# A change to a kernel

A Trainium2 kernel in raw Bass. Each change is traced through the code before it is run; then its result is given, and at the end why.

## The inputs

From the reference program:

~~~python
kernel_name = 'mk_gnn_preln_d2_gnn_r8_8ed162'
~~~

The reference program's inputs, by name, type and shape:

~~~text
x: float32 [12500, 32]
src: int32 [412500]
dst: int32 [412500]
edge_attr_4: float32 [412500, 4]
edge_attr_8: float32 [412500, 8]
L0_gnn_W: float32 [64, 32]
L0_gnn_b: float32 [32]
L1_gnn_W1: float32 [8, 64]
L1_gnn_b1: float32 [64]
L1_gnn_W2: float32 [64, 64]
L1_gnn_b2: float32 [64]
L1_gnn_W3: float32 [64, 256]
L1_gnn_b3: float32 [256]
L1_gnn_Ws: float32 [8, 8]
L1_gnn_Wv: float32 [8, 8]
~~~

## The kernel

This version passes the check below.

~~~python
import concourse.bass as bass
from concourse import mybir
from contextlib import ExitStack
N = 12500
E = 412500
F = 32
MUL = 8
HR = 64
NB = 8
NTP = 4 * MUL * MUL
EPS = 1e-5
P = 128
C = 12
CHUNK = P * C
S = -(-E // CHUNK)
TWICE = S * CHUNK - E
MASKED = TWICE // C
assert TWICE % C == 0 and S % 2 == 1
PAIRS = C // 2
W = 56
NWIN = -(-N // W)
NPAD = N + W
GRP = 4
NG = C // GRP
B = MUL * MUL
TW = 7 * B
NP = 125
NJ = N // NP
QB = P // F
NQ = NJ // QB
JB = 15
JC = 16
K_ID, K_IOTA, K_COMB, K_THR = 0, P, P + W, P + W + 2 * F
K_ALL = K_THR + NWIN
def constants():
    import numpy as np
    k = np.zeros((P, K_ALL), np.float32)
    k[:, K_ID:K_ID + P] = np.eye(P)
    k[:, K_IOTA:K_IOTA + W] = np.arange(W)
    scale = 1.0 / np.sqrt(2.0 * MUL) / np.sqrt(16.0)
    for w in range(MUL):
        for i in range(3):
            col = K_COMB + F + MUL + w * 3 + i
            if i > 0:
                k[(i - 1) * MUL + w, col] = scale
            k[(3 + i) * MUL + w, col] = scale
        for u in range(MUL):
            k[w * MUL + u, K_COMB + w] = scale
            k[B + w * MUL + u, K_COMB + w] = scale / np.sqrt(3.0)
            k[B + w * MUL + u, K_COMB + F + MUL + w * 3] = scale
    k[:, K_THR:] = np.arange(1, NWIN + 1) * W
    return k
def walk(eng, passes, step, at_start, at_end=None):
    even, odd = (S + 1) // 2, S // 2
    with eng.Fori(0, passes) as r:
        at_start(r)
        step(r=r, n=r * S, s=0, slot=0, use=r * even, then=r * odd)
        step(r=r, n=r * S + 1, s=1, slot=1, use=r * odd, then=r * even + 1)
        with eng.Fori(0, (S - 3) // 2) as i:
            step(r=r, n=r * S + i * 2 + 2, s=i * 2 + 2, slot=0, use=r * even + i + 1, then=r * odd + i + 1)
            step(r=r, n=r * S + i * 2 + 3, s=i * 2 + 3, slot=1, use=r * odd + i + 1, then=r * even + i + 2)
        step(r=r, n=r * S + (S - 1), s=S - 1, slot=0, use=r * even + (even - 1), then=None)
        if at_end is not None:
            at_end(r)
def is_early(s):
    return isinstance(s, int) and s < 2
def is_last(s):
    return isinstance(s, int) and s == S - 1
def edges_of(s, a):
    if isinstance(s, int):
        rows = a[min(s * CHUNK, E - CHUNK):min(s * CHUNK, E - CHUNK) + CHUNK]
    else:
        rows = a[bass.ds(s * CHUNK, CHUNK)]
    if len(rows.shape) == 1:
        return rows.rearrange("(p c) -> p c", c=C)
    return rows.rearrange("(p c) k -> p (c k)", c=C)
def gnn(nc, x, src, dst, ea4, ea8, w0, b0, w1, b1, w2, b2, w3, b3, ws, wv, consts, out):
    f32, i32 = mybir.dt.float32, mybir.dt.int32
    ALU, ACT, AX = mybir.AluOpType, mybir.ActivationFunctionType, mybir.AxisListType
    with ExitStack() as ctx:
        ctx.enter_context(nc.allow_non_contiguous_dma(reason="the small weights and tables, once"))
        def sb(name, shape, dt=f32):
            return ctx.enter_context(nc.sbuf_tensor(name, shape, dt))
        def sem(name):
            return ctx.enter_context(nc.semaphore(name))
        nodes = sb("nodes", [P, 2 * NJ * F])
        x_sb = nodes[:, 0:NJ * F].rearrange("p (j f) -> p j f", f=F)
        h_sb = nodes[:, NJ * F:].rearrange("p (j f) -> p j f", f=F)
        lin_sb = sb("lin_sb", [P, NJ, F])
        work = sb("work", [P, C * TW])
        stat = sb("stat", [P, 3, NJ])
        rcount = sb("rcount", [P, NJ])
        hT = sb("hT", [P, 2, NP])
        agg_t = sb("agg_t", [P, NPAD])
        agg_m = sb("agg_m", [P, NPAD])
        dst_all = agg_t[:, 0:3 * CHUNK].bitcast(i32).rearrange("p (q e) -> p q e", q=3)
        low = sb("low", [P, 3])
        span = sb("span", [P, 3])
        base0 = sb("base0", [P, S])
        base = sb("base", [P, S])
        base_at = sb("base_at", [1, S], i32)
        span_row = sb("span_row", [1, 3 * P])
        over = sb("over", [1, NWIN])
        widest = sb("widest", [1, 2])
        npass = sb("npass", [1, 1], i32)
        src_sb = sb("src_sb", [P, 2, C], i32)
        dst_sb = sb("dst_sb", [P, 2, C], i32)
        sh_sb = sb("sh_sb", [P, 2, C, 4])
        rad_sb = sb("rad_sb", [P, 2, C * NB])
        local = sb("local", [P, C])
        onehot = sb("onehot", [P, 2, C, W])
        rows = sb("rows", [P, 2, C, 2 * F])
        shared = sb("shared", [P, 2 * C * 2 * 3 * MUL + C * 3 * MUL])
        act1 = shared[:, 0:PAIRS * P].rearrange("p (a q e) -> p a q e", a=2, q=3)
        radT = shared[0:C * NB, PAIRS * P:PAIRS * P + P]
        n_coef = 2 * C * 3 * MUL
        coef = shared[:, 0:n_coef].rearrange("p (a c g u) -> p a c g u", a=2, c=C, g=3)
        coef_v = shared[:, n_coef:2 * n_coef].rearrange("p (a c i u) -> p a c i u", a=2, c=C, i=3)
        dots = shared[:, 2 * n_coef:].rearrange("p (c u i) -> p c u i", c=C, i=3)
        hidden = sb("hidden", [P, 2, C * P])
        act2 = hidden[:, :, 0:PAIRS * P]
        act2_1 = hidden[0:HR + 1]
        prod = [t[:, 0:C * TW].rearrange("p (c k) -> p c k", c=C) for t in (work, nodes)]
        k_sb = sb("k_sb", [P, K_ALL])
        ident = k_sb[:, K_ID:K_ID + P]
        w_self0 = sb("w_self0", [P, P])
        w_self1 = sb("w_self1", [P, P])
        w_mean = sb("w_mean", [P, F + 1])
        bias0 = sb("bias0", [P, F])
        w1_sb = sb("w1_sb", [C * NB, PAIRS, P])
        w2_sb = sb("w2_sb", [P, P])
        lin_flat = lin_sb[:].rearrange("p j f -> p (j f)")
        w3_raw = lin_flat[0:HR + 1, 0:NTP]
        w3_sb = sb("w3_sb", [HR + 1, NTP])
        b1_sb = sb("b1_sb", [P, 1])
        b2_sb = sb("b2_sb", [P, 1])
        ps = ctx.enter_context(nc.psum_tensor("ps", [P, 8, 512], f32))
        PS_IN, PS_H = 6, 7
        PS_M, PS_T = 6, 7
        h_dram = [nc.dram_tensor(f"h{k}_dram", [N, F], f32, kind="Internal").ap() for k in range(2)]
        act2_dram = nc.dram_tensor("act2_dram", [S, HR, PAIRS, 2, P], f32, kind="Internal").ap()
        low_dram = nc.dram_tensor("low_dram", [3 * P], f32, kind="Internal").ap()
        span_dram = nc.dram_tensor("span_dram", [3 * P], f32, kind="Internal").ap()
        zeroed, zeroed2 = sem("zeroed"), sem("zeroed2")
        x_in, k_in, weights_in, dst_in = sem("x_in"), sem("k_in"), sem("weights_in"), sem("dst_in")
        prep, ones = sem("prep"), sem("ones")
        spans, spans_out, spans_in = sem("spans"), sem("spans_out"), sem("spans_in")
        tables = sem("tables")
        norm, squared, rooted = sem("norm"), sem("squared"), sem("rooted")
        h_ready, h_out = sem("h_ready"), sem("h_out")
        turned, hT_ready, self_ready, self_used = sem("turned"), sem("hT_ready"), sem("self_ready"), sem("self_used")
        summed, node_step, out_ready, out_sent = sem("summed"), sem("node_step"), sem("out_ready"), sem("out_sent")
        pool_go = sem("pool_go")
        class Layer:
            def __init__(self, k):
                self.start = sem(f"start{k}")
                self.src_in = [sem(f"src_in{k}{a}") for a in range(2)]
                self.dst_in = [sem(f"dst_in{k}{a}") for a in range(2)]
                self.rad_in = [sem(f"rad_in{k}{a}") for a in range(2)]
                self.rows_in = [sem(f"rows_in{k}{a}") for a in range(2)]
                self.based = sem(f"based{k}")
                self.masked = sem(f"masked{k}")
                self.onehot = sem(f"onehot{k}")
                self.scattered = sem(f"scattered{k}")
                self.added = sem(f"added{k}")
                self.tick = sem(f"tick{k}")
                self.shifted = sem(f"shifted{k}")
        L0, L1 = Layer(0), Layer(1)
        turned_in, radT_done = sem("turned_in"), sem("radT_done")
        hid1, act1_done, hid2, act2_done = sem("hid1"), sem("act1_done"), sem("hid2"), sem("act2_done")
        scaled, dotted, coef_done = sem("scaled"), sem("dotted"), sem("coef_done")
        act2_out = [sem(f"act2_out{a}") for a in range(2)]
        act2_in = [sem(f"act2_in{a}") for a in range(2)]
        tpw, prod_a, prod_b, reduced, feats = sem("tpw"), sem("prod_a"), sem("prod_b"), sem("reduced"), sem("feats")
        block = ctx.enter_context(nc.Block())
        NW = QB * 5 + 2 + C + 2 * 3 + 2
        def hidden_of(s):
            at = act2_dram[s:s + 1] if isinstance(s, int) else act2_dram[bass.ds(s, 1)]
            return at.rearrange("a h q b e -> h (a q) b e")
        @block.sync
        def _(sp):
            sp.dma_start(x_sb[0:NP], x.rearrange("(p j) f -> p j f", j=NJ)).then_inc(x_in, 16)
            sp.dma_start(k_sb[:], consts).then_inc(k_in, 16)
            sp.wait_ge(zeroed2, 1)
            full = 2 * P
            sp.dma_start(dst_all[:, 0:2], dst[0:full * CHUNK].rearrange("(q p e) -> p q e", q=2, e=CHUNK)).then_inc(dst_in, 16)
            sp.dma_start(dst_all[0:S - 1 - full, 2], dst[full * CHUNK:(S - 1) * CHUNK].rearrange("(p e) -> p e", e=CHUNK)).then_inc(dst_in, 16)
            sp.dma_start(dst_all[S - 1 - full:S - full, 2], dst[E - CHUNK:E].rearrange("(p e) -> p e", e=CHUNK)).then_inc(dst_in, 16)
            sp.wait_ge(zeroed, 1)
            for q in range(QB):
                sp.dma_start(w_self0[q * F:q * F + F, q * F:q * F + F], w0[0:F]).then_inc(weights_in, 16)
                sp.dma_start(w_self1[q * F:q * F + MUL, q * F:q * F + MUL], ws).then_inc(weights_in, 16)
                for i in range(3):
                    at = q * F + MUL + i
                    sp.dma_start(w_self1[at:at + 3 * MUL - 2:3, at:at + 3 * MUL - 2:3], wv).then_inc(weights_in, 16)
            sp.dma_start(w_mean[64:64 + F, 0:F], w0[F:2 * F]).then_inc(weights_in, 16)
            sp.dma_start(bias0[:], b0.unsqueeze(0).broadcast_to([P, F])).then_inc(weights_in, 16)
            for c in range(C):
                sp.dma_start(w1_sb[c * NB:c * NB + NB, c // 2, (c % 2) * HR:(c % 2) * HR + HR], w1).then_inc(weights_in, 16)
            for a in range(2):
                half = slice(a * HR, a * HR + HR)
                sp.dma_start(w2_sb[half, half], w2).then_inc(weights_in, 16)
                sp.dma_start(b1_sb[half], b1.unsqueeze(1)).then_inc(weights_in, 16)
                sp.dma_start(b2_sb[half], b2.unsqueeze(1)).then_inc(weights_in, 16)
            sp.dma_start(w3_raw[0:HR], w3).then_inc(weights_in, 16)
            sp.dma_start(w3_raw[HR:HR + 1], b3.unsqueeze(0)).then_inc(weights_in, 16)
            sp.wait_ge(spans, 3)
            sp.dma_start(low_dram.rearrange("(q p) -> p q", q=3), low[:]).then_inc(spans_out, 16)
            sp.dma_start(span_dram.rearrange("(q p) -> p q", q=3), span[:]).then_inc(spans_out, 16)
            sp.wait_ge(spans_out, 32)
            sp.dma_start(base0[:], low_dram[0:S].unsqueeze(0).broadcast_to([P, S])).then_inc(spans_in, 16)
            sp.dma_start(span_row[:], span_dram.unsqueeze(0)).then_inc(spans_in, 16)
            sp.wait_ge(h_ready, 1)
            sp.dma_start(h_dram[0].rearrange("(p j) f -> p j f", j=NJ), h_sb[0:NP]).then_inc(h_out, 16)
            sp.wait_ge(tables, 1)
            passes = sp.value_load(npass[0:1, 0:1], min_val=1, max_val=NWIN)
            def load0(r, n, s, slot, use, then):
                sp.wait_ge(L0.added, n + 1)
                sp.dma_start(src_sb[:, slot], edges_of(s, src)).then_inc(L0.src_in[slot], 16)
                sp.dma_start(dst_sb[:, slot], edges_of(s, dst)).then_inc(L0.dst_in[slot], 16)
                sp.dma_start(rad_sb[:, slot], edges_of(s, ea8)).then_inc(L0.rad_in[slot], 16)
            walk(sp, passes, load0, lambda r: sp.wait_ge(L0.start, r + 1))
            sp.wait_ge(h_ready, 2)
            sp.dma_start(h_dram[1].rearrange("(p j) f -> p j f", j=NJ), h_sb[0:NP]).then_inc(h_out, 16)
            sp.wait_ge(act2_out[0], passes * (32 * ((S + 1) // 2)) + 32)
            sp.sem_inc(L1.tick)
            sp.wait_ge(act2_out[1], passes * (32 * (S // 2)) + 32)
            sp.sem_inc(L1.tick)
            def load1(r, n, s, slot, use, then):
                sp.wait_ge(scaled, n + 1)
                sp.dma_start(src_sb[:, slot], edges_of(s, src)).then_inc(L1.src_in[slot], 16)
                sp.wait_ge(tpw, n * NG + NG)
                sp.dma_start(act2_1[0:HR, slot], hidden_of(s).rearrange("h q b e -> h (q b e)")).then_inc(act2_in[slot], 16)
                sp.wait_ge(feats, n * NG + NG)
                sp.dma_start(dst_sb[:, slot], edges_of(s, dst)).then_inc(L1.dst_in[slot], 16)
                sp.dma_start(sh_sb[:, slot].rearrange("p c k -> p (c k)"), edges_of(s, ea4)).then_inc(L1.dst_in[slot], 16)
            walk(sp, passes, load1, lambda r: sp.wait_ge(L1.start, r + 1))
            for half in range(2):
                sp.wait_ge(out_ready, half + 1)
                js = slice(half * (NJ // 2), (half + 1) * (NJ // 2))
                sp.dma_start(out.rearrange("(p j) f -> p j f", j=NJ)[:, js], x_sb[0:NP, js]).then_inc(out_sent, 16)
            sp.wait_ge(out_sent, 32)
        @block.gpsimd
        def _(pool):
            pool.wait_ge(tables, 1)
            passes = pool.value_load(npass[0:1, 0:1], min_val=1, max_val=NWIN)
            for k, L in enumerate((L0, L1)):
                pool.wait_ge(h_out, 16 * (k + 1))
                pool.sem_inc(pool_go)
                def gather(r, n, s, slot, use, then):
                    pool.wait_ge(L.src_in[slot], use * 16 + 16)
                    pool.sem_inc(L.tick)
                    if k == 0:
                        pool.wait_ge(L.scattered, n + 1)
                        pool.sem_inc(L.tick)
                    else:
                        pool.wait_ge(scaled, n + 1)
                        pool.sem_inc(L.tick)
                        pool.wait_ge(dotted, n + 1)
                        pool.sem_inc(L.tick)
                    for c in range(C):
                        pool.indirect_dma_start(
                            out=rows[:, slot, c, 0:F], out_offset=None, in_=h_dram[k],
                            in_offset=bass.IndirectOffsetOnAxis(ap=src_sb[:, slot, c:c + 1], axis=0),
                            bounds_check=N - 1, oob_is_err=False).then_inc(L.rows_in[slot], 16)
                def start(r):
                    pool.wait_ge(L.start, r + 1)
                    pool.sem_inc(L.tick)
                walk(pool, passes, gather, start)
        @block.scalar
        def _(act):
            def norm_help(k):
                act.wait_ge(norm, 7 * k + 3)
                nc.scalar.activation(work[0:NP, 0:NJ * F], h_sb[0:NP].rearrange("p j f -> p (j f)"), ACT.Square).then_inc(squared, 1)
                act.wait_ge(norm, 7 * k + 5)
                nc.scalar.activation(stat[0:NP, 2], stat[0:NP, 1], ACT.Sqrt).then_inc(rooted, 1)
            def self_help(k):
                for q in range(NQ):
                    act.wait_ge(turned, k * NQ + q + 1)
                    if q + k * NQ >= 2:
                        act.wait_ge(self_ready, k * NQ + q - 1)
                    nc.scalar.activation(hT[:, q % 2], ps[:, q % 2, 0:NP], ACT.Copy).then_inc(hT_ready, 1)
            norm_help(0)
            self_help(0)
            act.sem_inc(act2_done, 1)
            for a in range(2):
                act.sem_inc(act2_out[a], 32)
            act.wait_ge(tables, 1)
            passes = act.value_load(npass[0:1, 0:1], min_val=1, max_val=NWIN)
            def mlp(r, n, s, slot, use, then):
                act.wait_ge(turned_in, n + 1)
                nc.scalar.activation(radT, ps[0:C * NB, PS_IN, 384:512], ACT.Copy).then_inc(radT_done, 1)
                for half in range(2):
                    act.wait_ge(hid1, n * 2 + (half + 1))
                    nc.scalar.activation(act1[:, half].rearrange("p q e -> p (q e)"), ps[:, PS_IN, 0:384], ACT.Silu,
                                         bias=b1_sb[:, 0:1]).then_inc(act1_done, 1)
                    act.wait_ge(hid2, n * 2 + (half + 1))
                    if half == 0:
                        act.wait_ge(act2_out[slot], use * 32 + 32)
                    nc.scalar.activation(act2[:, slot, half * 3 * P:(half + 1) * 3 * P], ps[:, PS_H, 0:384],
                                         ACT.Silu, bias=b2_sb[:, 0:1]).then_inc(act2_done, 1)
                act.wait_ge(act2_done, n * 2 + 3)
                for b in range(2):
                    act.dma_start(hidden_of(s)[:, :, b], act2[b * HR:(b + 1) * HR, slot].rearrange("h (q e) -> h q e", e=P)
                                  ).then_inc(act2_out[slot], 16)
            walk(act, passes, mlp, lambda r: act.wait_ge(L0.start, r + 1))
            norm_help(1)
            self_help(1)
            act.sem_inc(scaled, 2)
            def scale(r, n, s, slot, use, then):
                act.wait_ge(L1.rows_in[slot], use * (16 * C) + 16 * C)
                act.wait_ge(L1.dst_in[slot], use * 32 + 32)
                act.wait_ge(prod_b, n * NG + NG)
                nc.scalar.activation(coef[:, slot, :, 0], rows[:, slot, :, 0:MUL], ACT.Copy)
                for c in range(C):
                    nc.scalar.activation(coef[:, slot, c, 1], rows[:, slot, c, 0:MUL], ACT.Copy,
                                         scale=sh_sb[:, slot, c, 0:1])
                    last_scale = nc.scalar.activation(
                        coef_v[:, slot, c], rows[:, slot, c, MUL:F].rearrange("p (u i) -> p i u", i=3), ACT.Copy,
                        scale=sh_sb[:, slot, c, 0:1])
                last_scale.then_inc(scaled, 1)
            walk(act, passes, scale, lambda r: act.wait_ge(L1.start, r + 1))
        @block.vector
        def _(dve):
            nc.vector.memset(dst_all[:, 2], 0).then_inc(zeroed2, 1)
            for t in (w_self0, w_self1, w_mean, w1_sb, w2_sb):
                nc.vector.memset(t[:], 0.0)
            nc.vector.memset(rows[:], 0.0)
            nc.vector.memset(agg_m[:], 0.0).then_inc(zeroed, 1)
            dve.wait_ge(zeroed, 1)
            nc.vector.memset(rows[:, :, :, F:F + 1], 1.0)
            nc.vector.memset(w_mean[96:97, F:F + 1], 1.0).then_inc(zeroed, 1)
            dve.wait_ge(zeroed, 2)
            def layer_norm(k):
                xv, hv, n0 = x_sb[0:NP], h_sb[0:NP], 7 * k
                mean, var, root = (stat[0:NP, a] for a in range(3))
                nc.vector.tensor_reduce(mean, xv, AX.X, ALU.add).then_inc(norm, 1)
                dve.wait_ge(norm, n0 + 1)
                nc.vector.tensor_scalar(mean, mean, 1.0 / F, None, ALU.mult).then_inc(norm, 1)
                dve.wait_ge(norm, n0 + 2)
                nc.vector.tensor_tensor(hv, xv, mean.unsqueeze(2).broadcast_to([NP, NJ, F]), ALU.subtract).then_inc(norm, 1)
                dve.wait_ge(squared, k + 1)
                nc.vector.tensor_reduce(var, work[0:NP, 0:NJ * F].rearrange("p (j f) -> p j f", f=F), AX.X, ALU.add).then_inc(norm, 1)
                dve.wait_ge(norm, n0 + 4)
                nc.vector.tensor_scalar(var, var, 1.0 / F, EPS, ALU.mult, ALU.add).then_inc(norm, 1)
                dve.wait_ge(rooted, k + 1)
                nc.vector.reciprocal(mean, root).then_inc(norm, 1)
                dve.wait_ge(norm, n0 + 6)
                nc.vector.tensor_tensor(hv, hv, mean.unsqueeze(2).broadcast_to([NP, NJ, F]), ALU.mult).then_inc(norm, 1)
                dve.wait_ge(norm, n0 + 7)
                nc.vector.tensor_scalar(hv, hv, 0.0, None, ALU.max).then_inc(h_ready, 1)
            def own_part(k):
                for q in range(NQ):
                    dve.wait_ge(self_ready, k * NQ + q + 1)
                    js = slice(q * QB, q * QB + QB)
                    got = ps[0:NP, 2 + q % 2, 0:P].rearrange("p (j f) -> p j f", f=F)
                    add = bias0[0:NP].unsqueeze(1).broadcast_to([NP, QB, F]) if k == 0 else x_sb[0:NP, js]
                    nc.vector.tensor_tensor(lin_sb[0:NP, js], got, add, ALU.add).then_inc(self_used, 1)
            dve.wait_ge(x_in, 16)
            layer_norm(0)
            dve.wait_ge(dst_in, 48)
            nc.vector.tensor_reduce(low[:], dst_all, AX.X, ALU.min).then_inc(spans, 1)
            nc.vector.tensor_reduce(span[:], dst_all, AX.X, ALU.max).then_inc(spans, 1)
            dve.wait_ge(spans, 2)
            nc.vector.tensor_tensor(span[:], span[:], low[:], ALU.subtract).then_inc(spans, 1)
            dve.wait_ge(spans_in, 32)
            nc.vector.tensor_reduce(widest[:, 0:1], span_row[:], AX.X, ALU.max).then_inc(prep, 1)
            dve.wait_ge(prep, 1)
            dve.wait_ge(k_in, 16)
            nc.vector.tensor_scalar(over[:], k_sb[0:1, K_THR:K_THR + NWIN], widest[:, 0:1], None, ALU.is_le).then_inc(prep, 1)
            dve.wait_ge(prep, 2)
            nc.vector.tensor_reduce(widest[:, 1:2], over[:], AX.X, ALU.add).then_inc(prep, 1)
            dve.wait_ge(prep, 3)
            nc.vector.tensor_scalar(npass[:], widest[:, 1:2], 1.0, None, ALU.add).then_inc(prep, 1)
            nc.vector.tensor_copy(base_at[:], base0[0:1]).then_inc(prep, 1)
            nc.vector.tensor_copy(base[:], base0[:]).then_inc(prep, 1)
            dve.wait_ge(prep, 6)
            nc.vector.memset(agg_t[:], 0.0).then_inc(tables, 1)
            dve.wait_ge(weights_in, 16 * NW)
            nc.vector.tensor_scalar(w_self1[:], w_self1[:], MUL ** -0.5, None, ALU.mult).then_inc(prep, 1)
            for g, own in enumerate((2, 0, 1, 3)):
                nc.vector.tensor_copy(w3_sb[:, g * B:(g + 1) * B].rearrange("p (w u) -> p w u", w=MUL),
                                      w3_raw[:, own * B:(own + 1) * B].rearrange("p (u w) -> p w u", w=MUL)).then_inc(prep, 1)
            dve.wait_ge(prep, 11)
            own_part(0)
            passes = dve.value_load(npass[0:1, 0:1], min_val=1, max_val=NWIN)
            iota = k_sb[:, K_IOTA:K_IOTA + W].unsqueeze(1).broadcast_to([P, C, W])
            def one_hot(L, r, n, s, slot, between=None):
                start = base[:, s:s + 1] if isinstance(s, int) else base[:, bass.ds(s, 1)]
                nc.vector.tensor_tensor(local[:], dst_sb[:, slot], start.broadcast_to([P, C]), ALU.subtract).then_inc(L.based, 1)
                if between is not None:
                    between()
                dve.wait_ge(L.based, n + 1)
                if is_last(s):
                    nc.vector.memset(local[0:MASKED], -1.0).then_inc(L.masked, 1)
                    dve.wait_ge(L.masked, r + 1)
                nc.vector.tensor_tensor(onehot[:, slot], iota, local[:].unsqueeze(2).broadcast_to([P, C, W]),
                                        ALU.is_equal).then_inc(L.onehot, 1)
            def window(s):
                at = base_at[0:1, s:s + 1] if isinstance(s, int) else base_at[0:1, bass.ds(s, 1)]
                return dve.value_load(at, min_val=0, max_val=N)
            def next_windows(L, each, credit):
                def at_end(r):
                    dve.wait_ge(L.added, (r + 1) * (S * each) + credit)
                    nc.vector.tensor_scalar(base[:], base[:], float(W), None, ALU.add).then_inc(L.shifted, 1)
                    dve.wait_ge(L.shifted, r * 2 + 1)
                    nc.vector.tensor_scalar(base_at[:], base[0:1], float(N), None, ALU.min).then_inc(L.shifted, 1)
                    dve.wait_ge(L.shifted, r * 2 + 2)
                    dve.sem_inc(L.start)
                return at_end
            dve.sem_inc(L0.added, 2)
            dve.sem_inc(L0.start)
            def sum_rows(r, n, s, slot, use, then):
                dve.wait_ge(L0.dst_in[slot], use * 16 + 16)
                dve.wait_ge(L0.scattered, n + 1)
                one_hot(L0, r, n, s, slot)
                at = window(s)
                dve.wait_ge(L0.scattered, n + 3)
                dve.wait_ge(L0.added, n + 2)
                cols = agg_m[64:128, bass.ds(at, W)]
                nc.vector.tensor_tensor(cols, cols, ps[64:128, slot, 0:W], ALU.add).then_inc(L0.added, 1)
            walk(dve, passes, sum_rows, lambda r: None, next_windows(L0, 1, 2))
            nb = -(-NJ // JB)
            for b in range(nb):
                js = slice(b * JB, min(NJ, b * JB + JB))
                wide = js.stop - js.start
                got = ps[0:NP, b, 0:wide * (F + 1)].rearrange("p (j f) -> p j f", f=F + 1)
                if b == 0:
                    dve.wait_ge(h_out, 16)
                    nc.vector.tensor_copy(base_at[:], base0[0:1])
                    nc.vector.tensor_copy(base[:], base0[:]).then_inc(prep, 1)
                dve.wait_ge(summed, b + 1)
                nc.vector.tensor_scalar(rcount[0:NP, js], got[:, :, F], 1.0, None, ALU.max).then_inc(node_step, 1)
                dve.wait_ge(node_step, 5 * b + 1)
                nc.vector.reciprocal(rcount[0:NP, js], rcount[0:NP, js]).then_inc(node_step, 1)
                dve.wait_ge(node_step, 5 * b + 2)
                h = h_sb[0:NP, js]
                nc.vector.tensor_tensor(h, got[:, :, 0:F], rcount[0:NP, js].unsqueeze(2).broadcast_to([NP, wide, F]),
                                        ALU.mult).then_inc(node_step, 1)
                dve.wait_ge(node_step, 5 * b + 3)
                nc.vector.tensor_tensor(h, h, lin_sb[0:NP, js], ALU.add).then_inc(node_step, 1)
                dve.wait_ge(node_step, 5 * b + 4)
                nc.vector.scalar_tensor_tensor(out=x_sb[0:NP, js], in0=h, scalar=0.0, in1=x_sb[0:NP, js],
                                               op0=ALU.max, op1=ALU.add).then_inc(node_step, 1)
            dve.wait_ge(node_step, 5 * nb)
            layer_norm(1)
            own_part(1)
            dve.wait_ge(prep, 12)
            dve.wait_ge(h_out, 32)
            dve.wait_ge(self_used, 2 * NQ)
            for t in prod:
                nc.vector.memset(t[:, :, 0:B], 0.0)
            nc.vector.memset(agg_m[64:128], 0.0)
            dve.wait_ge(act2_out[0], passes * (32 * ((S + 1) // 2)) + 32)
            dve.wait_ge(act2_out[1], passes * (32 * (S // 2)) + 32)
            nc.vector.memset(hidden[HR:HR + 1], 1.0).then_inc(ones, 1)
            dve.sem_inc(feats, 2 * NG)
            dve.sem_inc(prod_b, 2 * NG)
            dve.sem_inc(dotted, 2)
            dve.sem_inc(L1.added, 1)
            dve.sem_inc(L1.start)
            def weights_of(g):
                return ps[:, 2 * g:2 * g + 2].rearrange("p b (t k) -> p (b t) k", k=NTP)
            def add_window(n_added, at):
                dve.wait_ge(L1.added, n_added * 2 + 1)
                for agg, bank in ((agg_t, PS_T), (agg_m, PS_M)):
                    cols = agg[:, bass.ds(at, W)]
                    nc.vector.tensor_tensor(cols, cols, ps[:, bank, 0:W], ALU.add).then_inc(L1.added, 1)
            def products(r, n, s, slot, use, then):
                before2 = None if is_early(s) else window(s - 2)
                before, here = (window(s - 1), window(s)) if is_last(s) else (None, None)
                dve.wait_ge(L1.dst_in[slot], use * 32 + 32)
                dve.wait_ge(L1.scattered, n * NG + NG)
                def vectors_by_sh1():
                    dve.wait_ge(L1.rows_in[slot], use * (16 * C) + 16 * C)
                    nc.vector.tensor_tensor(
                        dots[:], rows[:, slot, :, MUL:F].rearrange("p c (u i) -> p c u i", i=3),
                        sh_sb[:, slot, :, 1:4].unsqueeze(2).broadcast_to([P, C, MUL, 3]), ALU.mult).then_inc(dotted, 1)
                one_hot(L1, r, n, s, slot, vectors_by_sh1)
                dve.wait_ge(dotted, n + 3)
                nc.vector.tensor_reduce(coef[:, slot, :, 2], dots[:], AX.X, ALU.add).then_inc(coef_done, 1)
                if not is_early(s):
                    add_window(n - 2, before2)
                def times_scalars(g):
                    m, ts = n * NG + g, slice(g * GRP, g * GRP + GRP)
                    dve.wait_ge(tpw, m + 1 + 2 * NG)
                    if g == 0:
                        dve.wait_ge(coef_done, n + 1)
                        dve.wait_ge(scaled, n + 3)
                    nc.vector.tensor_tensor(
                        prod[slot][:, ts, 4 * B:7 * B].rearrange("p t (g w u) -> p t g w u", g=3, w=MUL),
                        weights_of(g)[:, :, 0:3 * B].rearrange("p t (g w u) -> p t g w u", g=3, w=MUL),
                        coef[:, slot, ts].unsqueeze(3).broadcast_to([P, GRP, 3, MUL, MUL]), ALU.mult).then_inc(prod_a, 1)
                def times_vectors(g):
                    ts = slice(g * GRP, g * GRP + GRP)
                    nc.vector.tensor_tensor(
                        prod[slot][:, ts, B:4 * B].rearrange("p t (i w u) -> p t i w u", i=3, w=MUL),
                        weights_of(g)[:, :, 3 * B:4 * B].rearrange("p t (w u) -> p t w u", w=MUL).unsqueeze(2).broadcast_to([P, GRP, 3, MUL, MUL]),
                        coef_v[:, slot, ts].unsqueeze(3).broadcast_to([P, GRP, 3, MUL, MUL]), ALU.mult).then_inc(prod_b, 1)
                def sum_over_u(g):
                    m, ts = n * NG + g, slice(g * GRP, g * GRP + GRP)
                    dve.wait_ge(prod_a, m + 1)
                    dve.wait_ge(prod_b, m + 1 + 2 * NG)
                    nc.vector.tensor_reduce(
                        prod[slot][:, ts, 0:3 * MUL], prod[slot][:, ts, 2 * B:5 * B].rearrange("p t (k u) -> p t k u", u=MUL),
                        AX.X, ALU.add).then_inc(reduced, 1)
                def times_sh1(g):
                    ts = slice(g * GRP, g * GRP + GRP)
                    dve.wait_ge(reduced, n * NG + g + 1)
                    nc.vector.tensor_tensor(
                        prod[slot][:, ts, 3 * MUL:6 * MUL].rearrange("p t (i w) -> p t i w", i=3),
                        prod[slot][:, ts, 2 * MUL:3 * MUL].unsqueeze(2).broadcast_to([P, GRP, 3, MUL]),
                        sh_sb[:, slot, ts, 1:4].unsqueeze(3).broadcast_to([P, GRP, 3, MUL]), ALU.mult).then_inc(feats, 1)
                times_scalars(0)
                times_vectors(0)
                for g in range(1, NG):
                    times_scalars(g)
                    sum_over_u(g - 1)
                    times_vectors(g)
                    times_sh1(g - 1)
                sum_over_u(NG - 1)
                times_sh1(NG - 1)
                if is_last(s):
                    dve.wait_ge(L1.scattered, n * NG + 2 * NG)
                    add_window(n - 1, before)
                    dve.wait_ge(L1.scattered, n * NG + 3 * NG)
                    add_window(n, here)
            walk(dve, passes, products, lambda r: None, next_windows(L1, 2, 1))
            nb = -(-NJ // JC)
            dve.wait_ge(self_used, 2 * NQ)
            for b in range(nb):
                js = slice(b * JC, min(NJ, b * JC + JC))
                wide = js.stop - js.start
                dve.wait_ge(summed, -(-NJ // JB) + b + 1)
                ins = nc.vector.tensor_tensor(x_sb[0:NP, js], ps[0:NP, b, 0:wide * F].rearrange("p (j f) -> p j f", f=F),
                                              lin_sb[0:NP, js], ALU.add)
                if b in (3, nb - 1):
                    ins.then_inc(out_ready, 1)
        @block.tensor
        def _(pe):
            pe.wait_ge(k_in, 16)
            pe.wait_ge(weights_in, 16 * NW)
            pe.wait_ge(zeroed, 2)
            def own_part(k):
                wt = w_self0 if k == 0 else w_self1
                def product(q):
                    pe.wait_ge(hT_ready, k * NQ + q + 1)
                    if k * NQ + q >= 2:
                        pe.wait_ge(self_used, k * NQ + q - 1)
                    nc.tensor.matmul(ps[0:NP, 2 + q % 2, 0:P], hT[:, q % 2], wt[:], start=True, stop=True).then_inc(self_ready, 1)
                pe.wait_ge(h_ready, k + 1)
                for q in range(NQ):
                    if q >= 2:
                        pe.wait_ge(hT_ready, k * NQ + q - 1)
                    nc.tensor.transpose(ps[:, q % 2, 0:NP], h_sb[0:NP, q * QB:q * QB + QB].rearrange("p j f -> p (j f)"),
                                        k_sb[0:NP, K_ID:K_ID + NP]).then_inc(turned, 1)
                    if q >= 1:
                        product(q - 1)
                product(NQ - 1)
            own_part(0)
            pe.sem_inc(L0.scattered, 2)
            pe.wait_ge(tables, 1)
            passes = pe.value_load(npass[0:1, 0:1], min_val=1, max_val=NWIN)
            pe.wait_ge(self_used, NQ)
            def turn_in(n, slot, use):
                pe.wait_ge(L0.rad_in[slot], use * 16 + 16)
                nc.tensor.transpose(ps[0:C * NB, PS_IN, 384:512], rad_sb[:, slot], ident).then_inc(turned_in, 1)
            def hidden1(n, half):
                if half == 0:
                    pe.wait_ge(radT_done, n + 1)
                else:
                    pe.wait_ge(act1_done, n * 2 + 1)
                for q in range(3):
                    ins = nc.tensor.matmul(ps[:, PS_IN, q * P:q * P + P], w1_sb[:, half * 3 + q], radT, start=True, stop=True)
                ins.then_inc(hid1, 1)
            def hidden2(n, half):
                pe.wait_ge(act1_done, n * 2 + half + 1)
                pe.wait_ge(act2_done, n * 2 + half + 1)
                nc.tensor.matmul(ps[:, PS_H, 0:3 * P], w2_sb[:], act1[:, half].rearrange("p q e -> p (q e)"),
                                 start=True, stop=True).then_inc(hid2, 1)
            def sum_rows(r, n, s, slot, use, then):
                turn_in(n, slot, use)
                for half in range(2):
                    hidden1(n, half)
                    hidden2(n, half)
                pe.wait_ge(L0.rows_in[slot], use * (16 * C) + 16 * C)
                pe.wait_ge(L0.onehot, n + 1)
                pe.wait_ge(L0.added, n + 1)
                for c in range(C):
                    ins = nc.tensor.matmul(ps[64:128, slot, 0:W], rows[:, slot, c], onehot[:, slot, c],
                                           start=(c == 0), stop=(c == C - 1))
                ins.then_inc(L0.scattered, 1)
            walk(pe, passes, sum_rows, lambda r: pe.wait_ge(L0.start, r + 1))
            pe.wait_ge(L0.start, passes + 1)
            for b in range(-(-NJ // JB)):
                for j in range(b * JB, min(NJ, b * JB + JB)):
                    at = (j - b * JB) * (F + 1)
                    ins = nc.tensor.matmul(ps[0:NP, b, at:at + F + 1], agg_m[64:128, j:j + NJ * (NP - 1) + 1:NJ],
                                           w_mean[64:128], start=True, stop=True)
                ins.then_inc(summed, 1)
            pe.wait_ge(prep, 11)
            own_part(1)
            pe.wait_ge(self_used, 2 * NQ)
            pe.sem_inc(L1.scattered, 2 * NG)
            pe.sem_inc(tpw, 2 * NG)
            pe.wait_ge(ones, 1)
            def weights(n, g, slot, use):
                if g == 0:
                    pe.wait_ge(act2_in[slot], use * 16 + 16)
                for t in range(GRP):
                    tile = (g * GRP + t) * P
                    ins = nc.tensor.matmul(ps[:, 2 * g + t // 2, (t % 2) * NTP:(t % 2 + 1) * NTP],
                                           act2_1[:, slot, tile:tile + P], w3_sb[:], start=True, stop=True)
                ins.then_inc(tpw, 1)
            def scatter(n, g, slot):
                if g == 0:
                    pe.wait_ge(L1.onehot, n + 1)
                    pe.wait_ge(L1.added, n * 2 + 1)
                pe.wait_ge(feats, n * NG + g + 1 + 2 * NG)
                for t in range(GRP):
                    c = g * GRP + t
                    flags = dict(start=(c == 0), stop=(c == C - 1))
                    nc.tensor.matmul(ps[:, PS_T, 0:W], prod[slot][:, c, 5 * B:7 * B], onehot[:, slot, c], **flags)
                    ins = nc.tensor.matmul(ps[:, PS_M, 0:W], prod[slot][:, c, 0:2 * B], onehot[:, slot, c], **flags)
                ins.then_inc(L1.scattered, 1)
            def start(r):
                pe.wait_ge(L1.start, r + 1)
                weights(r * S, 0, 0, r * ((S + 1) // 2))
                weights(r * S, 1, 0, None)
                weights(r * S, 2, 0, None)
            def group_steps(r, n, s, slot, use, then):
                if not is_last(s):
                    pe.wait_ge(prod_b, n * NG + 3 * NG)
                    weights(n + 1, 0, 1 - slot, then)
                    weights(n + 1, 1, 1 - slot, None)
                scatter(n, 0, slot)
                if not is_last(s):
                    weights(n + 1, 2, 1 - slot, None)
                scatter(n, 1, slot)
                scatter(n, 2, slot)
            walk(pe, passes, group_steps, start)
            pe.wait_ge(L1.start, passes + 1)
            for b in range(-(-NJ // JC)):
                for j in range(b * JC, min(NJ, b * JC + JC)):
                    at = (j - b * JC) * F
                    cols = slice(j, j + NJ * (NP - 1) + 1, NJ)
                    nc.tensor.matmul(ps[0:NP, b, at:at + F], agg_t[:, cols], k_sb[:, K_COMB:K_COMB + F], start=True, stop=False)
                    ins = nc.tensor.matmul(ps[0:NP, b, at:at + F], agg_m[:, cols], k_sb[:, K_COMB + F:K_COMB + 2 * F],
                                           start=False, stop=True)
                ins.then_inc(summed, 1)
_INS = ['x', 'src', 'dst', 'edge_attr_4', 'edge_attr_8', 'L0_gnn_W', 'L0_gnn_b', 'L1_gnn_W1', 'L1_gnn_b1', 'L1_gnn_W2',
        'L1_gnn_b2', 'L1_gnn_W3', 'L1_gnn_b3', 'L1_gnn_Ws', 'L1_gnn_Wv']
def kernel(**inputs):
    import numpy as np
    import concourse.bacc as bacc
    from concourse.bass_utils import run_bass_kernel_spmd
    nc = bacc.Bacc("TRN2", target_bir_lowering=False, num_devices=1)
    arrays, args = {}, []
    for name in _INS:
        arrays[f"in_{name}"] = np.ascontiguousarray(inputs[name])
    arrays["in_constants"] = constants()
    for name, a in arrays.items():
        args.append(nc.dram_tensor(name, a.shape, mybir.dt.from_np(a.dtype), kind="ExternalInput").ap())
    args.append(nc.dram_tensor("out_x", (N, F), mybir.dt.float32, kind="ExternalOutput").ap())
    gnn(nc, *args)
    result = run_bass_kernel_spmd(nc, [arrays], core_ids=[0])
    return result.results[0]["out_x"]
~~~

## The check

Each version is built for the chip and then run in the instruction-level simulator with its race detector on. The run must end, and the outputs must be finite and agree with the reference within bounds. A version can fail by a data race, a semaphore race, a deadlock, NaN or inf, wrong values, a read of memory that it has not written, or a refusal by the build. The simulator fills memory that was never written with NaN and refuses most reads of bytes that still belong to an earlier tile. The race detector takes semaphore waits and drains, with what follows from them, as order. Queue order serves between TensorE's matmuls and transposes, except in the row-tile case below; on another engine it does not order a compute instruction's write after an earlier compute instruction's read, whatever the distance. It also counts as data races, when nothing orders them, two engines on one PSUM bank and 32-partition quadrant, reads included; two matmuls from different row tiles of one tiling mode into one bank and quadrant; and two Pool instructions in which different Q7 cores both read or both write the same 16 partitions, the cores being counted from each operand's start partition. A wait on an engine's compute instruction covers its earlier compute instructions. Most reads of SBUF or PSUM bytes last written under another tensor's name are refused, padding included.

## Change 1, to the kernel above

~~~diff
--- before.py
+++ after.py
@@ -119,7 +119,7 @@
         dots = shared[:, 2 * n_coef:].rearrange("p (c u i) -> p c u i", c=C, i=3)
         hidden = sb("hidden", [P, 2, C * P])
         act2 = hidden[:, :, 0:PAIRS * P]
-        act2_1 = hidden[0:HR + 1]
+        act2_1 = hidden
         prod = [t[:, 0:C * TW].rearrange("p (c k) -> p c k", c=C) for t in (work, nodes)]
         k_sb = sb("k_sb", [P, K_ALL])
         ident = k_sb[:, K_ID:K_ID + P]
@@ -131,12 +131,13 @@
         w2_sb = sb("w2_sb", [P, P])
         lin_flat = lin_sb[:].rearrange("p j f -> p (j f)")
         w3_raw = lin_flat[0:HR + 1, 0:NTP]
-        w3_sb = sb("w3_sb", [HR + 1, NTP])
+        w3_sb = sb("w3_sb", [P, NTP])
+        sums_sb = sb("sums_sb", [P, 4 * B])
         b1_sb = sb("b1_sb", [P, 1])
         b2_sb = sb("b2_sb", [P, 1])
         ps = ctx.enter_context(nc.psum_tensor("ps", [P, 8, 512], f32))
         PS_IN, PS_H = 6, 7
-        PS_M, PS_T = 6, 7
+        PS_SUM, PS_TURN = 6, 7
         h_dram = [nc.dram_tensor(f"h{k}_dram", [N, F], f32, kind="Internal").ap() for k in range(2)]
         act2_dram = nc.dram_tensor("act2_dram", [S, HR, PAIRS, 2, P], f32, kind="Internal").ap()
         low_dram = nc.dram_tensor("low_dram", [3 * P], f32, kind="Internal").ap()
@@ -171,6 +172,7 @@
         scaled, dotted, coef_done = sem("scaled"), sem("dotted"), sem("coef_done")
         act2_out = [sem(f"act2_out{a}") for a in range(2)]
         act2_in = [sem(f"act2_in{a}") for a in range(2)]
+        copied, sums_turned = sem("copied"), sem("sums_turned")
         tpw, prod_a, prod_b, reduced, feats = sem("tpw"), sem("prod_a"), sem("prod_b"), sem("reduced"), sem("feats")
         block = ctx.enter_context(nc.Block())
         NW = QB * 5 + 2 + C + 2 * 3 + 2
@@ -307,6 +309,10 @@
             norm_help(1)
             self_help(1)
             act.sem_inc(scaled, 2)
+            act.sem_inc(copied, 1)
+            def copy_sums(n):
+                act.wait_ge(L1.scattered, n * NG + 3 * NG)
+                nc.scalar.activation(sums_sb[0:W], ps[0:W, PS_SUM, 0:4 * B], ACT.Copy).then_inc(copied, 1)
             def scale(r, n, s, slot, use, then):
                 act.wait_ge(L1.rows_in[slot], use * (16 * C) + 16 * C)
                 act.wait_ge(L1.dst_in[slot], use * 32 + 32)
@@ -318,12 +324,17 @@
                     last_scale = nc.scalar.activation(
                         coef_v[:, slot, c], rows[:, slot, c, MUL:F].rearrange("p (u i) -> p i u", i=3), ACT.Copy,
                         scale=sh_sb[:, slot, c, 0:1])
+                    if c == 3 and not is_early(s):
+                        copy_sums(n - 2)
                 last_scale.then_inc(scaled, 1)
+                if is_last(s):
+                    copy_sums(n - 1)
+                    copy_sums(n)
             walk(act, passes, scale, lambda r: act.wait_ge(L1.start, r + 1))
         @block.vector
         def _(dve):
             nc.vector.memset(dst_all[:, 2], 0).then_inc(zeroed2, 1)
-            for t in (w_self0, w_self1, w_mean, w1_sb, w2_sb):
+            for t in (w_self0, w_self1, w_mean, w1_sb, w2_sb, w3_sb):
                 nc.vector.memset(t[:], 0.0)
             nc.vector.memset(rows[:], 0.0)
             nc.vector.memset(agg_m[:], 0.0).then_inc(zeroed, 1)
@@ -379,7 +390,7 @@
             dve.wait_ge(weights_in, 16 * NW)
             nc.vector.tensor_scalar(w_self1[:], w_self1[:], MUL ** -0.5, None, ALU.mult).then_inc(prep, 1)
             for g, own in enumerate((2, 0, 1, 3)):
-                nc.vector.tensor_copy(w3_sb[:, g * B:(g + 1) * B].rearrange("p (w u) -> p w u", w=MUL),
+                nc.vector.tensor_copy(w3_sb[0:HR + 1, g * B:(g + 1) * B].rearrange("p (w u) -> p w u", w=MUL),
                                       w3_raw[:, own * B:(own + 1) * B].rearrange("p (u w) -> p w u", w=MUL)).then_inc(prep, 1)
             dve.wait_ge(prep, 11)
             own_part(0)
@@ -448,11 +459,14 @@
             dve.wait_ge(prep, 12)
             dve.wait_ge(h_out, 32)
             dve.wait_ge(self_used, 2 * NQ)
+            nc.vector.memset(sums_sb[:], 0.0)
             for t in prod:
                 nc.vector.memset(t[:, :, 0:B], 0.0)
             nc.vector.memset(agg_m[64:128], 0.0)
             dve.wait_ge(act2_out[0], passes * (32 * ((S + 1) // 2)) + 32)
             dve.wait_ge(act2_out[1], passes * (32 * (S // 2)) + 32)
+            nc.vector.memset(hidden[HR:P], 0.0).then_inc(ones, 1)
+            dve.wait_ge(ones, 1)
             nc.vector.memset(hidden[HR:HR + 1], 1.0).then_inc(ones, 1)
             dve.sem_inc(feats, 2 * NG)
             dve.sem_inc(prod_b, 2 * NG)
@@ -461,11 +475,13 @@
             dve.sem_inc(L1.start)
             def weights_of(g):
                 return ps[:, 2 * g:2 * g + 2].rearrange("p b (t k) -> p (b t) k", k=NTP)
-            def add_window(n_added, at):
+            def add_window(n_added, slot, at):
+                dve.wait_ge(sums_turned, n_added + 1)
                 dve.wait_ge(L1.added, n_added * 2 + 1)
-                for agg, bank in ((agg_t, PS_T), (agg_m, PS_M)):
+                for k, agg in enumerate((agg_m, agg_t)):
                     cols = agg[:, bass.ds(at, W)]
-                    nc.vector.tensor_tensor(cols, cols, ps[:, bank, 0:W], ALU.add).then_inc(L1.added, 1)
+                    turned_sums = ps[:, PS_TURN, (2 * slot + k) * P:(2 * slot + k) * P + W]
+                    nc.vector.tensor_tensor(cols, cols, turned_sums, ALU.add).then_inc(L1.added, 1)
             def products(r, n, s, slot, use, then):
                 before2 = None if is_early(s) else window(s - 2)
                 before, here = (window(s - 1), window(s)) if is_last(s) else (None, None)
@@ -479,8 +495,6 @@
                 one_hot(L1, r, n, s, slot, vectors_by_sh1)
                 dve.wait_ge(dotted, n + 3)
                 nc.vector.tensor_reduce(coef[:, slot, :, 2], dots[:], AX.X, ALU.add).then_inc(coef_done, 1)
-                if not is_early(s):
-                    add_window(n - 2, before2)
                 def times_scalars(g):
                     m, ts = n * NG + g, slice(g * GRP, g * GRP + GRP)
                     dve.wait_ge(tpw, m + 1 + 2 * NG)
@@ -513,6 +527,8 @@
                         sh_sb[:, slot, ts, 1:4].unsqueeze(3).broadcast_to([P, GRP, 3, MUL]), ALU.mult).then_inc(feats, 1)
                 times_scalars(0)
                 times_vectors(0)
+                if not is_early(s):
+                    add_window(n - 2, slot, before2)
                 for g in range(1, NG):
                     times_scalars(g)
                     sum_over_u(g - 1)
@@ -521,10 +537,8 @@
                 sum_over_u(NG - 1)
                 times_sh1(NG - 1)
                 if is_last(s):
-                    dve.wait_ge(L1.scattered, n * NG + 2 * NG)
-                    add_window(n - 1, before)
-                    dve.wait_ge(L1.scattered, n * NG + 3 * NG)
-                    add_window(n, here)
+                    add_window(n - 1, 1 - slot, before)
+                    add_window(n, slot, here)
             walk(dve, passes, products, lambda r: None, next_windows(L1, 2, 1))
             nb = -(-NJ // JC)
             dve.wait_ge(self_used, 2 * NQ)
@@ -603,7 +617,7 @@
             pe.wait_ge(self_used, 2 * NQ)
             pe.sem_inc(L1.scattered, 2 * NG)
             pe.sem_inc(tpw, 2 * NG)
-            pe.wait_ge(ones, 1)
+            pe.wait_ge(ones, 2)
             def weights(n, g, slot, use):
                 if g == 0:
                     pe.wait_ge(act2_in[slot], use * 16 + 16)
@@ -615,14 +629,20 @@
             def scatter(n, g, slot):
                 if g == 0:
                     pe.wait_ge(L1.onehot, n + 1)
-                    pe.wait_ge(L1.added, n * 2 + 1)
+                    pe.wait_ge(copied, n + 1)
                 pe.wait_ge(feats, n * NG + g + 1 + 2 * NG)
-                for t in range(GRP):
-                    c = g * GRP + t
-                    flags = dict(start=(c == 0), stop=(c == C - 1))
-                    nc.tensor.matmul(ps[:, PS_T, 0:W], prod[slot][:, c, 5 * B:7 * B], onehot[:, slot, c], **flags)
-                    ins = nc.tensor.matmul(ps[:, PS_M, 0:W], prod[slot][:, c, 0:2 * B], onehot[:, slot, c], **flags)
+                for c in range(g * GRP, g * GRP + GRP):
+                    first = prod[slot][:, c, 0:1]
+                    features = bass.AP(first.tensor, first.offset, [list(first.ap[0]), [5 * B, 2], [1, 2 * B]])
+                    ins = nc.tensor.matmul(ps[0:W, PS_SUM, 0:4 * B], onehot[:, slot, c], features,
+                                           start=(c == 0), stop=(c == C - 1))
                 ins.then_inc(L1.scattered, 1)
+            def turn_sums(n, slot):
+                pe.wait_ge(copied, n + 2)
+                for k in range(2):
+                    at = (2 * slot + k) * P
+                    ins = nc.tensor.transpose(ps[:, PS_TURN, at:at + P], sums_sb[:, k * P:(k + 1) * P], ident)
+                ins.then_inc(sums_turned, 1)
             def start(r):
                 pe.wait_ge(L1.start, r + 1)
                 weights(r * S, 0, 0, r * ((S + 1) // 2))
@@ -632,12 +652,17 @@
                 if not is_last(s):
                     pe.wait_ge(prod_b, n * NG + 3 * NG)
                     weights(n + 1, 0, 1 - slot, then)
+                if not (isinstance(s, int) and s == 0):
+                    turn_sums(n - 1, 1 - slot)
+                if not is_last(s):
                     weights(n + 1, 1, 1 - slot, None)
                 scatter(n, 0, slot)
                 if not is_last(s):
                     weights(n + 1, 2, 1 - slot, None)
                 scatter(n, 1, slot)
                 scatter(n, 2, slot)
+                if is_last(s):
+                    turn_sums(n, slot)
             walk(pe, passes, group_steps, start)
             pe.wait_ge(L1.start, passes + 1)
             for b in range(-(-NJ // JC)):
~~~

### Trace

1. The hunks in order.
 - `act2_1 = hidden`: layer-1 stationary now spans 128 partitions, not 65.
 - `w3_sb` becomes [128, 256]; new `sums_sb` [128, 256]; banks 6/7 renamed `PS_SUM`/`PS_TURN`.
 - New semaphores `copied`, `sums_turned`.
 - ACT: `copied` credit of 1; `copy_sums` (bank 6 to `sums_sb`) inside `scale` at c == 3 and at the last step.
 - DVE: memsets of `w3_sb`, `sums_sb`, `hidden[HR:P]`; `ones` now counts to 2; w3 copies limited to 65 rows.
 - DVE: `add_window` reads bank 7 quarters by slot and moves after `times_vectors(0)`; the `L1.scattered` waits at the last step go.
 - PE: `ones` wait of 2; `scatter` makes one [56, 256] product in bank 6 and waits `copied`, no longer `L1.added`; `turn_sums` transposes into bank 7; `group_steps` calls it.

2. Space. S = 269, NWIN = 224. Bytes per partition: nodes 25600, lin 12800, work 21504, stat/rcount/hT 2600, agg_t and agg_m 100448, low/span 24, three base tables 3228, span_row/over/widest/npass 2444, src/dst/sh/rad/local 1392, onehot 5376, rows 6144, shared 5760, hidden 12288, k_sb 1888, w_self0/1, w_mean and bias0 1284, w1 3072, w2 512, w3 1024, biases 8, sums 1024. The total is 208420, against about 212,800 usable. About 4.4 KB stays free, which holds small padding too.

3. New operands. `features` covers c*448 + [0,128) and c*448 + [320,448); the largest end is 11*448+448 = 5376, inside `work` and `nodes`. The stationary `onehot[:, slot, c]` is 128 x 56 and the output is [56, 256], 1 KiB of bank 6. The element counts agree (2 x 128 = 256), though the moving operand has two free dims and the output one. The Trainium skill does not say that these must match in form. Bank 7 quarters end at (2*1+1)*128+128 = 512 columns, one bank.

4. Values. Is the mapping kept? Columns 0:2B gave the M sums and 5B:7B the T sums. Now k = 0 is the M half and pairs with `agg_m`, k = 1 the T half with `agg_t`. Transposed columns 0:56 are the window positions. Kept.

5. Unwritten bytes. `sums_sb` rows 56 to 127 come from the memset, ordered before PE by `pe.wait_ge(ones, 2)`. `hidden[HR:P]` is zeroed, then row 64 set to one after `dve.wait_ge(ones, 1)`. `w3_sb` rows 65 to 127 are zeroed before `zeroed`, and the copies write rows 0:65 after it. The rows in 65:128 contribute 0*0. Closed. ACT's first write of `sums_sb` follows `L1.scattered`, whose PE producer followed `ones`. Closed.

6. Counts. `copied` starts at 1 and reaches m+2 after `copy_sums(m)`. `turn_sums(m)` waits m+2. `scatter(n)` waits n+1, which is `copy_sums(n-1)`. `L1.scattered` starts at 2*3 = 6 and reaches (m+3)*3 after step m, matching `n * NG + 3 * NG`. `add_window(m)` waits `sums_turned` m+1. All agree, also across passes, since n runs on.

7. Deadlock? Middle trip n = 10 on PE: `prod_b` for step 10, weights(11, 0), then `turn_sums(9)` needing `copied` 11, that is `copy_sums(9)` in ACT's `scale(11)`. That needs rows and sh of step 11, which wait for scale, dots and feats of step 9, and `prod_b` of step 9, plus scatter(9). All lie behind PE's position. DVE's products(11) runs group 0 with weights(11, 0), already issued, then `add_window(9)` needs `turn_sums(9)`. No cycle. At the last step, `copy_sums(n-1)` needs only scatter(n-1), and scatter(n) follows `turn_sums(n-1)`. No cycle.

8. `sums_sb` reuse: `copy_sums(m)` overwrites what `turn_sums(m-1)` read. It waits for scatter(m), which PE issues after `turn_sums(m-1)`, and that wait covers the earlier PE instructions. Closed. Bank 6: scatter(n)'s first matmul waits `copied` n+1, so ACT's read of step n-1 is finished. Closed.

9. Bank 7: does PE write it while DVE reads it? The slot quarters keep bytes apart, but the Trainium skill's PSUM page makes the hazard bank × quadrant, disjoint columns included. Transposes cover all 128 partitions of bank 7; `add_window` reads all 128.
 Middle trip, n = 10: `turn_sums(9)` against `add_window(8)`, which DVE runs in products(10) between `times_vectors(0)` and `times_scalars(1)`. PE has waited `pe.wait_ge(prod_b, n * NG + 3 * NG)` = 39. Credit 6 plus 11 steps of 3 makes 39, so all vector products of step 10 are done, the later ones after `add_window(8)`. Ordered. In reverse, `sums_turned` holds `add_window(9)` back until `turn_sums(9)`.

10. Last step, s = 268, n = 268 in pass 0. The `prod_b` wait sits under `if not is_last(s)`, so it is skipped. `turn_sums(267, 1)` waits only `copied` 269, from ACT's `copy_sums(267)`. ACT reached that through scale(268), whose waits cover `prod_b` and feats of step 266, and through scatter(267). None covers products(268). DVE runs `add_window(266, 0, ...)` in products(268), after `times_scalars(0)`, which waits for scale(268). Its own wait, `sums_turned` 267, is met by `turn_sums(266)`. So DVE's read of bank 7 and PE's `turn_sums(267)` write have no order in either direction.

11. The tail of the same step repeats it. DVE issues `add_window(267, 1, before)` after `times_sh1(2)`, waiting only for `sums_turned` 268 and `L1.added`. PE issues scatter(268), then `turn_sums(268, 0)`, waiting for `copied` 270. PE's last knowledge of DVE is feats of step 268, which comes before `add_window(267)`. `scatter` formerly waited `L1.added`; that wait is gone and `turn_sums` has none. PE's write of quarters 0 and 1 is unordered with DVE's read of quarters 2 and 3 in the same bank and quadrants.

12. Weighing. The counts, values and space close, and no cycle was found. Two pairs on bank 7 in the final step of the first pass lack any order; each is a PE write against a DVE read. They do not depend on the schedule for lack of order, since no semaphore path joins them. A lesser risk is a builder objection to the two-dimensional moving operand. The forecast is a data race by PSUM bank conflict, met first at `turn_sums(n - 1, 1 - slot)` or at the tail transposes.

Verdict before the run: it fails with a data race (chance of passing: 5 in 100).

### Result

The version failed with a data race.

~~~text
PsumBankConflict: PSUM bank conflict (core 0): PE WRITE(ps) and the earlier DVE READ(ps) both use PSUM bank 7, partitions 0-31, and nothing orders them: the earlier instruction is DVE instruction #5774 and engine PE is only synchronized with DVE instructions through #5765.
Prior Instruction I-2478 : DVE TensorTensor out=[dt.float32@agg_t_set:R[DVE_tmp_2479][[12556, 128], [1, 56]]] in=[dt.float32@agg_t_set:R[DVE_tmp_2479][[12556, 128], [1, 56]], dt.float32@ps_set+3712:[[4096, 128], [1, 56]]] op=AluOpType.add  update:S[added1]++1
Current Instruction I-3464 :  PE Matmult wait:S[copied]>=R[PE_tmp_3461] out=[dt.float32@ps_set+3840:[[4096, 128], [1, 128]]] in=[dt.float32@k_sb_set:[[472, 128], [1, 128]], dt.float32@sums_sb_set:[[256, 128], [1, 128]]] start_tensor_calc=True stop_tensor_calc=True is_transpose=True tile_size=(128, 128) tile_position=(0, 0) 
~~~

## Trying a fix

Step 10 found it: DVE's read at `ps` 3712 is `add_window(266, 0, ...)`, k = 1; PE's write at 3840 is `turn_sums(267, 1)`, k = 0. Only `copied` guards it. Waiting inside `turn_sums` for `L1.added` also closes step 11's tail pair.

~~~diff
--- before.py
+++ after.py
@@ -640,4 +640,5 @@
             def turn_sums(n, slot):
                 pe.wait_ge(copied, n + 2)
+                pe.wait_ge(L1.added, n * 2 + 1)
                 for k in range(2):
                     at = (2 * slot + k) * P
~~~

`L1.added` starts at 1 and gains 2 per window, so `turn_sums(m)` now follows `add_window(m - 1)`. The wait for 535 covers window 266, and 537 covers window 267. Neither window needs the transpose being held: each needs only the preceding `sums_turned`, so no cycle appears. Later passes keep the running count. Space is unchanged. The remaining risk is a value or ordering fault after the former stop, which looks small. Chance of passing: 92 in 100.

The patched version passed the check.

The pass confirms that ordering `turn_sums` behind the preceding window closes the reported pair. It does not show the tail pair failing alone, and the patched version was not run on a chip. The patch cures the fault. It gives up the last step's overlap of these transposes with `add_window`; elsewhere `prod_b` already orders them. The forecast's "each needs only the preceding `sums_turned`" is false: `add_window` also has `dve.wait_ge(L1.added, n_added * 2 + 1)`.

## Why change 1 failed

The deciding rule is in the PSUM page of the Trainium skill: a write by one engine and a read by another on one bank and 32-partition quadrant need an order, even at disjoint columns.

The passing kernel protected its window sums with `pe.wait_ge(L1.added, n * 2 + 1)` in `scatter`. The change moved the writes that `add_window` reads into `turn_sums`, and the wait did not move with them.

A chip would be harmed if the two overlap: the page gives `PSUM_COLLISION`, status 1004 and mostly wrong data for the reader. Not run.

The trace in hindsight. The forecast was right. Step 10 decided it, by finding that the last step skips the `prod_b` wait. Step 9 holds too: that wait orders the same accesses in the other steps. Step 7 is too narrow where it says that at the last step `copy_sums(n-1)` needs only scatter(n-1): the copy also stands behind ACT's own `scale(n)` with its waits. Those are met by work that PE has already issued or that does not need the held transpose, so there is still no cycle.

The byte total of 208420, the `prod_b` value 39 and the `copied` targets 269 and 270 recount correctly.

The tail pair of step 11, `turn_sums(268, 0)` against `add_window(267, 1, before)`, is not shown by the message. The patched version orders it as well: there the wait is for 537 = 1 + 2*268. The pass also shows that the build takes the two-dimensional moving operand of step 3.

To carry over. When a change moves a PSUM bank's writes into a new helper, check that some wait, direct or through a chain, still orders them after the last reads of that bank and quadrant, and trace the peeled last step, where a guarded wait that orders the other steps may be skipped. Between two engines, disjoint columns in one bank and quadrant are no protection.
